# A change to a kernel

A Trainium2 kernel in Tile for eight cores. Each change is traced through the code before it is run; then its result is given, and at the end why.

## The inputs

From the reference program:

~~~python
kernel_name = 'mk_conv_preact_d2_conv_nchw48_2c24cf'
~~~

The reference program's inputs, by name, type and shape, before any split over the cores:

~~~text
x: bfloat16 [2, 48, 512, 512]
L0_conv_qkv_w: bfloat16 [144, 48, 1, 1]
L0_conv_dw_w: bfloat16 [144, 1, 3, 3]
L0_conv_proj_w: bfloat16 [48, 48, 1, 1]
L0_conv_temperature: bfloat16 [8, 1, 1]
L1_conv_down_w: bfloat16 [48, 48, 5]
L1_conv_down_b: bfloat16 [48]
L1_conv_right_w: bfloat16 [48, 48, 5]
L1_conv_right_b: bfloat16 [48]
L1_conv_left_w: bfloat16 [48, 48, 5]
L1_conv_left_b: bfloat16 [48]
~~~

## The kernel

This version passes the check below.

~~~python
import numpy as np
from concourse import mybir, bass
from concourse.libnrt import PhysicalAddress, get_dma_mask_from_physical, logical_to_physical_core_id
from concourse.kernels.custom_comms.mesh import tile_mesh_allgather_device, tile_mesh_alltoall_device
BF = mybir.dt.bfloat16
F32 = mybir.dt.float32
ALU = mybir.AluOpType
ACTF = mybir.ActivationFunctionType
AX = mybir.AxisListType
GROUPS = [list(range(8))]
W = 16
NR = 64
def input_shard_spec():
    return {}
def _bf(a):
    import ml_dtypes
    return np.ascontiguousarray(a).astype(ml_dtypes.bfloat16)
def _consts(nc):
    c = {}
    sel = np.zeros((9, 64, 100), np.float32)
    for ni in range(2):
        for nj in range(2):
            for i in range(4):
                for j in range(4):
                    o = (ni * 2 + nj) * 16 + i * 4 + j
                    for dr in range(3):
                        for ds in range(3):
                            sel[dr * 3 + ds, o, (4 * ni + i + dr) * 10 + 4 * nj + j + ds] = 1
    c["sel"] = nc.inline_tensor(_bf(sel), name="c_sel")
    m1 = np.zeros((128, 48), np.float32)
    for p in range(112):
        if p < 48 or p >= 64:
            ch = p % 64
            m1[p, (ch // 3) * 3:(ch // 3) * 3 + 3] = 1.0 / 48
    c["m1"] = nc.inline_tensor(m1, name="c_m1")
    m2 = np.zeros((96, 96), np.float32)
    for p in range(96):
        for q in range(96):
            if (p % 48) // 3 == (q % 48) // 3:
                m2[p, q] = 1.0 / 48
    c["m2"] = nc.inline_tensor(m2, name="c_m2")
    el = np.zeros((48, 113), np.float32)
    oh = np.zeros((48, 113), np.float32)
    for p in range(48):
        el[p, p] = 1
        el[p, 64 + p] = 1
        oh[p, 48] = 1
        oh[p, 112] = 1
    c["el"] = nc.inline_tensor(el, name="c_el")
    c["oh"] = nc.inline_tensor(oh, name="c_oh")
    c["i96f"] = nc.inline_tensor(np.eye(96, dtype=np.float32), name="c_i96f")
    c["i96"] = nc.inline_tensor(_bf(np.eye(128)[:, :96]), name="c_i96")
    ones = np.ones((34, 514), np.float32)
    ones[:, 0] = 0
    ones[:, 513] = 0
    c["ones"] = nc.inline_tensor(_bf(ones), name="c_ones")
    st = np.zeros((128, 2, 2, 96), np.float32)
    for cp in range(2):
        for rp in range(2):
            for ch in range(48):
                st[cp * 48 + ch, cp, rp, rp * 48 + ch] = 1
    c["st"] = nc.inline_tensor(_bf(st), name="c_st")
    mk = np.ones((8, 128, 4), np.float32)
    mk[0, :, 0] = 0
    mk[7, :, 1] = 0
    mk[:, :, 2] = 1 - mk[:, :, 1]
    c["mk"] = nc.inline_tensor(mk, name="c_mk")
    return c
def _phys(arm, rank):
    base = arm.logical - arm.logical % 8
    return logical_to_physical_core_id(base + rank, arm.node_id_4, trn_type="TRN2")
def _engines(src, dst, n):
    m = get_dma_mask_from_physical(src, dst)
    es = [e for e in range(16) if m >> e & 1]
    assert len(es) >= n
    return sum(1 << e for e in es[:n])
def _pass(cc, k):
    return cc.remote_sem_update_broadcast(cc.sems[k]).ins.remote_sem_inc()
def _ring_send(tc, cc, plans):
    for arm in tc.SwitchCoreId([mybir.EngineType.Pool], n=512):
        r = arm.logical % 8
        for dst, src, shift, sem, n in plans:
            pd = _phys(arm, (r + shift) % 8)
            pa = PhysicalAddress.from_phys(pd)
            cc.remote_dma(dst, src, remote_sem=sem, pid=pa.pnc, routing_id=pa.rid,
                          dma_engine_mask=_engines(arm.pa.phys, pd, n))
def _rsqrt_affine(nc, pool, s, eps, P, ab, tag):
    t = pool.tile([P, 2], F32, name="rs_" + tag)
    nc.vector.tensor_tensor(out=t[:, 0:1], in0=s[:, 0:1], in1=s[:, 0:1], op=ALU.mult)
    nc.vector.tensor_tensor(out=t[:, 1:2], in0=s[:, 1:2], in1=t[:, 0:1], op=ALU.subtract)
    nc.vector.tensor_scalar(out=t[:, 1:2], in0=t[:, 1:2], scalar1=0.0, scalar2=eps, op0=ALU.max, op1=ALU.add)
    nc.scalar.activation(out=t[:, 0:1], in_=t[:, 1:2], func=ACTF.Sqrt)
    nc.vector.reciprocal(out=ab[:, 0:1], in_=t[:, 0:1])
    nc.vector.scalar_tensor_tensor(out=ab[:, 1:2], in0=s[:, 0:1], scalar=-1.0, in1=ab[:, 0:1],
                                   op0=ALU.mult, op1=ALU.mult)
def _stats_allreduce(tc, pool, pp, raw, P, mavg, PO, tag):
    nc = tc.nc
    mine = pool.tile([128, 2], F32, name="sm_" + tag)
    every = pool.tile([128, 8, 2], F32, name="se_" + tag)
    nc.vector.memset(mine[:], 0.0)
    nc.vector.tensor_copy(out=mine[0:P, 0:1], in_=raw[0:P, 0:1])
    nc.vector.scalar_tensor_tensor(out=mine[0:P, 1:2], in0=raw[0:P, 0:1], scalar=raw[0:P, 0:1], in1=raw[0:P, 1:2],
                                   op0=ALU.mult, op1=ALU.add)
    tile_mesh_allgather_device(tc, every[:], mine[:], "R p f -> S p R f", replica_groups=GROUPS)
    ps = pp.tile([128, 512], F32, name="ps")
    K = mavg.shape[0]
    nc.tensor.matmul(ps[0:PO, 0:16], lhsT=mavg[:], rhs=every[0:K].rearrange("p r k -> p (r k)"), start=True, stop=True)
    s = pool.tile([PO, 2], F32, name="ss_" + tag)
    nc.vector.tensor_reduce(out=s[:], in_=ps[0:PO, 0:16].rearrange("p (r k) -> p k r", k=2), axis=AX.X, op=ALU.add)
    return s
KB_X, KB_Y, KB_BAND, KB_XP, KB_QK, KB_VST, KB_SQ = 0, 35072, 71936, 90368, 103168, 115456, 121600
KB_H4, KB_U, KB_XC, KB_SM = 133888, 150272, 175360, 191744
KB_A = (0, 41280)
KB_W = (82560, 99072)
KB_SB, KB_O1, KB_DP = 115584, 156544, 189312
NA = 160
def kernel(tc, ins, outs):
    nc = tc.nc
    out = outs[0]
    C = _consts(nc)
    pid = nc.partition_id()
    spid = nc.sync.partition_id()
    E = {"C": C, "pid": pid, "spid": spid, "out": out}
    E["gath"] = [[nc.dram_tensor(f"gath{b}{a}", [2, 48, 64, 512], BF) for a in range(4)] for b in range(2)]
    E["x1d"] = nc.dram_tensor("x1d", [2, 96, NR, 256], BF)
    E["hrd"] = [nc.dram_tensor(f"hrd{b}", [96, W, 256], BF) for b in range(2)]
    E["vd"] = nc.dram_tensor("vd", [2, 2, 24, 16, 4, 512], BF)
    E["od"] = nc.dram_tensor("od", [2, 48, 16, 2048], BF)
    E["xts"] = [nc.dram_tensor(f"xts{b}", [8, 96, 32 * 64], BF) for b in range(2)]
    E["xtr"] = [nc.dram_tensor(f"xtr{b}", [8, 96, 32 * 64], BF) for b in range(2)]
    with tc.sbuf_pool(name="const", bufs=1) as cp, tc.sbuf_pool(name="arena", bufs=1) as ar, \
            tc.psum_pool(name="pp", bufs=6) as pp, tc.psum_pool(name="pg", bufs=1) as pg:
        E.update(cp=cp, ar=ar, pp=pp, pg=pg)
        mk = cp.tile([128, 4], F32, name="mk")
        E["mk"] = mk
        xp0 = _load_x(tc, ins, 0, E, KB_X)
        nc.scalar.dma_start(out=mk[:], in_=C["mk"][bass.ds(pid, 1)].rearrange("o p f -> (o p) f"))
        _mask_x(tc, E, xp0)
        _setup_a(tc, ins, E)
        raw = _bn(tc, E, xp0, 0, 113)
        w1 = [_gn1(tc, E, raw, 0)]
        _setup_b(tc, ins, E)
        g = _conv(tc, E, 0, xp0, w1[0], lambda pr: _reload_x(tc, ins, 1, E, xp0, pr))
        _run(g, 22)
        xs1 = _load_s(tc, ins, 1, E, KB_H4)
        _setup_c(tc, ins, E)
        _run(g, 44)
        raw = _bn(tc, E, xs1, 1, 112)
        _run(g, 30)
        w1.append(_gn1(tc, E, raw, 1))
        _run(g, 10)
        _setup_e(tc, ins, E)
        _run(g, 30)
        _setup_d(tc, ins, E)
        _run(g)
        p = _post(tc, ins, E, 0)
        _run(p, 1)
        g = _conv(tc, E, 1, xp0, w1[1], None)
        _run(g, 50)
        _run(p, 1)
        _merge(g, 126, p, 200)
        _run(g)
        _masked(tc, E)
        p = _post(tc, ins, E, 1)
        _run(p, 1)
        g0 = _l1(tc, E, 0)
        _run(g0, 10)
        _run(p, 1)
        _merge(g0, 110, p, 200)
        g1 = _l1(tc, E, 1)
        _run(g0, SKEW - 120)
        _merge(g1, 1, g0, 1)
SKEW = 160
def _run(g, n=1 << 30):
    for _ in range(n):
        if next(g, g) is g:
            return False
    return True
def _merge(a, na, b, nb):
    la, lb, acc = True, True, 0.0
    both = na == nb
    k = 0
    while lb or (both and la):
        if la and (both or k < na):
            la = _run(a, 1)
        k += 1
        acc += nb / na
        while lb and (acc >= 1 or not la or (not both and k >= na)):
            lb = _run(b, 1)
            acc -= 1
            if both:
                break
def _ld(E, nc, shape, dt, src, name, pool=None, eng=None, **kw):
    t = (pool or E["cp"]).tile(shape, dt, name=name, **kw)
    (eng or nc.sync).dma_start(out=t[:], in_=src)
    return t
def _load_x(tc, ins, b, E, off):
    nc = tc.nc
    x, pid, C = ins["x"], E["pid"], E["C"]
    t = E["ar"].tile([113, 34, 514], BF, name="xpad", offset=off)
    r0 = pid * 64
    q = nc.sync
    for k in range(2):
        q.dma_start(out=t[0:48, 1 + 16 * k:17 + 16 * k, 1:513], in_=x[b, :, bass.ds(r0 + 16 * k, 16), :])
        q.dma_start(out=t[64:112, 1 + 16 * k:17 + 16 * k, 1:513], in_=x[b, :, bass.ds(r0 + 32 + 16 * k, 16), :])
    q.dma_start(out=t[49:64, 0:32, 1:513], in_=x[b, 0:15, 0:32, :])
    q.dma_start(out=t[49:64, 32:34, 1:513], in_=x[b, 0:15, 0:2, :])
    q.dma_start(out=t[48:49, :, :], in_=C["ones"][:].unsqueeze(0))
    q.dma_start(out=t[112:113, :, :], in_=C["ones"][:].unsqueeze(0))
    q.dma_start(out=t[0:48, 0:1, 1:513], in_=x[b, :, bass.ds((pid * 64 + 511) % 512, 1), :])
    q.dma_start(out=t[64:112, 33:34, 1:513], in_=x[b, :, bass.ds((pid * 64 + 64) % 512, 1), :])
    q.dma_start(out=t[0:48, 33:34, 1:513], in_=x[b, :, bass.ds(r0 + 32, 1), :])
    q.dma_start(out=t[64:112, 0:1, 1:513], in_=x[b, :, bass.ds(r0 + 31, 1), :])
    return t
def _reload_x(tc, ins, b, E, t, pr):
    nc = tc.nc
    x, pid = ins["x"], E["pid"]
    r0 = pid * 64
    q = nc.sync
    a, n = ((1, 7), (8, 8), (16, 8), (24, 10))[pr]
    m = n - (pr == 3)
    q.dma_start(out=t[0:48, a:a + n, 1:513], in_=x[b, :, bass.ds(r0 + a - 1, n), :])
    q.dma_start(out=t[64:112, a:a + m, 1:513], in_=x[b, :, bass.ds(r0 + 31 + a, m), :])
    if pr == 0:
        q.dma_start(out=t[0:48, 0:1, 1:513], in_=x[b, :, bass.ds((pid * 64 + 511) % 512, 1), :])
        q.dma_start(out=t[64:112, 0:1, 1:513], in_=x[b, :, bass.ds(r0 + 31, 1), :])
        nc.vector.tensor_scalar(out=t[0:49, 0, :], in0=t[0:49, 0, :], scalar1=E["mk"][0:49, 0:1], scalar2=None, op0=ALU.mult)
    if pr == 3:
        q.dma_start(out=t[64:112, 33:34, 1:513], in_=x[b, :, bass.ds((pid * 64 + 64) % 512, 1), :])
        nc.vector.tensor_scalar(out=t[64:113, 33, :], in0=t[64:113, 33, :], scalar1=E["mk"][64:113, 1:2], scalar2=None,
                                op0=ALU.mult)
def _mask_x(tc, E, t):
    nc, mk = tc.nc, E["mk"]
    for c in (0, 513):
        nc.gpsimd.memset(t[0:113, :, c:c + 1], 0.0)
    nc.vector.tensor_scalar(out=t[0:49, 0, :], in0=t[0:49, 0, :], scalar1=mk[0:49, 0:1], scalar2=None, op0=ALU.mult)
    nc.vector.tensor_scalar(out=t[64:113, 33, :], in0=t[64:113, 33, :], scalar1=mk[64:113, 1:2], scalar2=None, op0=ALU.mult)
def _load_s(tc, ins, b, E, off):
    nc = tc.nc
    x, pid = ins["x"], E["pid"]
    t = E["ar"].tile([112, 32, 512], BF, name="xs1", offset=off)
    nc.sync.dma_start(out=t[0:48], in_=x[b, :, bass.ds(pid * 64, 32), :])
    nc.sync.dma_start(out=t[64:112], in_=x[b, :, bass.ds(pid * 64 + 32, 32), :])
    nc.sync.dma_start(out=t[48:64], in_=x[b, 0:16, 0:32, :])
    return t
def _bn(tc, E, t, b, P):
    nc = tc.nc
    bs = E["cp"].tile([P, 32, 6], F32, name="bs")
    for k in range(32):
        nc.vector.bn_stats(out=bs[:, k, :], in_=t[:, 1 + k, 1:513] if P == 113 else t[:, k, :])
    raw = E["cp"].tile([P, 2], F32, name=f"raw{b}")
    nc.vector.bn_aggr(out=raw[:], in_=bs[:].rearrange("p a s -> p (a s)"))
    return raw
def _setup_a(tc, ins, E):
    nc = tc.nc
    C, cp = E["C"], E["cp"]
    q = nc.scalar
    E["m1"] = _ld(E, nc, [128, 48], F32, C["m1"][:], "m1", eng=q)
    wt = cp.tile([48, 144], BF, name="wt")
    E["wtf"] = cp.tile([48, 144], F32, name="wtf")
    q.dma_start(out=wt[:], in_=ins["L0_conv_qkv_w"][:].rearrange("o c a b -> c (o a b)"))
    nc.vector.tensor_copy(out=E["wtf"][:], in_=wt[:])
    E["el"] = _ld(E, nc, [48, 113], F32, C["el"][:], "el", eng=q)
    E["oh"] = _ld(E, nc, [48, 113], F32, C["oh"][:], "oh", eng=q)
def _gn1(tc, E, raw, b):
    nc = tc.nc
    cp, pp = E["cp"], E["pp"]
    s1 = _stats_allreduce(tc, cp, pp, raw, 112, E["m1"], 48, f"g1{b}")
    ab = cp.tile([48, 2], F32, name="ab1")
    _rsqrt_affine(nc, cp, s1, 1e-5, 48, ab, "g1")
    L = cp.tile([48, 113], F32, name="L")
    nc.vector.tensor_scalar(out=L[:], in0=E["el"][:], scalar1=ab[:, 0:1], scalar2=None, op0=ALU.mult)
    nc.vector.scalar_tensor_tensor(out=L[:], in0=E["oh"][:], scalar=ab[:, 1:2], in1=L[:], op0=ALU.mult, op1=ALU.add)
    ps = pp.tile([128, 512], F32, name="ps")
    nc.tensor.matmul(ps[0:113, 0:144], lhsT=L[:], rhs=E["wtf"][:], start=True, stop=True)
    w1 = cp.tile([113, 144], BF, name=f"w1{b}")
    nc.vector.tensor_copy(out=w1[:], in_=ps[0:113, 0:144])
    return w1
def _setup_b(tc, ins, E):
    nc = tc.nc
    C, cp, ar, pp = E["C"], E["cp"], E["ar"], E["pp"]
    q = nc.scalar
    dwt = cp.tile([9, 144], BF, name="dwt")
    q.dma_start(out=dwt[:], in_=ins["L0_conv_dw_w"][:].rearrange("o a h w -> (a h w) o"))
    band = ar.tile([100, 144, 64], BF, name="band", offset=KB_BAND)
    sel = _ld(E, nc, [9, 64, 100], BF, C["sel"][:], "sel", pool=ar, offset=KB_Y, eng=q)
    for o0 in range(0, 64, 3):
        n = min(3, 64 - o0)
        ps = pp.tile([128, 512], F32, name="ps")
        for j in range(n):
            nc.tensor.matmul(ps[0:100, j * 144:(j + 1) * 144], lhsT=sel[:, o0 + j, :], rhs=dwt[:], start=True, stop=True)
        dst = band[:, :, o0:o0 + n].rearrange("k c o -> k o c")
        srcp = ps[0:100, 0:144 * n].rearrange("k (o c) -> k o c", o=n)
        if (o0 // 3) % 3 == 0:
            nc.vector.tensor_copy(out=dst, in_=srcp)
        else:
            nc.scalar.copy(out=dst, in_=srcp)
    E["band"] = band
    E["onesb"] = cp.tile([128, 1], BF, name="onesb")
    nc.gpsimd.memset(E["onesb"][:], 1.0)
def _setup_c(tc, ins, E):
    nc = tc.nc
    C, cp, ar, pp = E["C"], E["cp"], E["ar"], E["pp"]
    q = nc.sync
    E["i96"] = _ld(E, nc, [128, 96], BF, C["i96"][:], "i96", eng=q)
    E["st"] = _ld(E, nc, [128, 2, 2, 96], BF, C["st"][:], "st", eng=q)
    E["m2"] = _ld(E, nc, [96, 96], F32, C["m2"][:], "m2", eng=q)
    E["i96f"] = _ld(E, nc, [96, 96], F32, C["i96f"][:], "i96f", eng=q)
    pw = cp.tile([128, 96], BF, name="pw")
    nc.gpsimd.memset(pw[:], 0.0)
    for h in range(2):
        q.dma_start(out=pw[48 * h:48 * h + 48, 48 * h:48 * h + 48],
                    in_=ins["L0_conv_proj_w"][:].rearrange("o c a b -> c (o a b)"))
    E["pw"] = pw
    E["onesf"] = cp.tile([96, 96], F32, name="onesf")
    nc.gpsimd.memset(E["onesf"][:], 1.0)
    tmpb = cp.tile([96, 8], BF, name="tmpb")
    q.dma_start(out=tmpb[:], in_=ins["L0_conv_temperature"][:].rearrange("h a b -> (a b) h").broadcast_to([96, 8]))
    E["temp"] = cp.tile([96, 8], F32, name="temp")
    nc.gpsimd.tensor_copy(out=E["temp"][:], in_=tmpb[:])
    E["lw"], E["bias"] = [], []
    E["ab2"] = [cp.tile([96, 2], F32, name=f"ab2_{b}") for b in range(2)]
def _setup_d(tc, ins, E):
    nc, ar = tc.nc, E["ar"]
    E["h4"] = ar.tile([128, 4, 2048], BF, name="h4", offset=KB_H4)
    nc.vector.memset(E["h4"][96:128], 0.0)
    E["xc"] = ar.tile([128, 2, 8, 2, 256], BF, name="xc", offset=KB_XC)
    nc.vector.memset(E["xc"][96:128], 0.0)
def _setup_e(tc, ins, E):
    nc = tc.nc
    cp, ar, pp = E["cp"], E["ar"], E["pp"]
    q = nc.sync
    for n, nm in enumerate(("down", "right", "left")):
        bt = cp.tile([96, 1], BF, name="bb_" + nm)
        bf = cp.tile([96, 1], F32, name="bf_" + nm)
        for h in range(2):
            q.dma_start(out=bt[48 * h:48 * h + 48, :], in_=ins[f"L1_conv_{nm}_b"][:].unsqueeze(1))
        nc.gpsimd.tensor_copy(out=bf[:], in_=bt[:])
        E["bias"].append(bf)
        lw = cp.tile([128, 3, 96], BF, name="lw_" + nm)
        nc.gpsimd.memset(lw[96:128], 0.0)
        wl = _ld(E, nc, [48, 48, 5], BF, ins[f"L1_conv_{nm}_w"][:], "wl", pool=ar, offset=KB_SM + 1152, eng=q)
        mt = ar.tile([48, 3, 2, 2, 48], BF, name="mt", offset=KB_SM)
        nc.vector.memset(mt[:], 0.0)
        for d in range(3):
            for po in range(2):
                for pi in range(2):
                    k = 2 + 2 * (d - 1) + pi - po
                    if 0 <= k < 5:
                        nc.scalar.copy(out=mt[:, d, po, pi, :], in_=wl[:, :, k])
        ps = pp.tile([128, 512], F32, name="ps")
        for d in range(3):
            for po in range(2):
                nc.tensor.matmul(ps[0:96, (d * 2 + po) * 48:(d * 2 + po + 1) * 48],
                                 lhsT=mt[:, d, po].rearrange("o a c -> o (a c)"), rhs=E["i96"][0:48, 0:48],
                                 start=True, stop=True)
        nc.vector.tensor_copy(out=lw[0:96].rearrange("p d o -> p (d o)"), in_=ps[0:96, 0:288])
        E["lw"].append(lw)
class _Ev:
    def __init__(self, nc, pat):
        self.nc, self.pat, self.k = nc, pat, 0
    def __call__(self, dst, src):
        c = self.pat[self.k % len(self.pat)]
        self.k += 1
        if c == "D":
            self.nc.vector.tensor_copy(out=dst, in_=src)
        else:
            self.nc.scalar.copy(out=dst, in_=src)
def _conv(tc, E, b, xpad, w1, reload):
    nc = tc.nc
    ar, pp, pg = E["ar"], E["pp"], E["pg"]
    xap = xpad[:]
    gA = pg.tile([96, 512], F32, name="gA")
    gB = pg.tile([96, 512], F32, name="gB")
    E["g"] = (gA, gB)
    def gslot(h):
        return gA[:, h * 96:(h + 1) * 96] if h < 5 else gB[:, (h - 5) * 96:(h - 4) * 96]
    ev = _Ev(nc, "DAADADADA")
    band, vd = E["band"], E["vd"]
    sqs = {}
    def norms(pr):
        if pr < 0:
            return
        s = sqs[pr]
        nc.vector.tensor_tensor(out=s[:, 0:2], in0=s[:, 0:2], in1=s[:, 2:4], op=ALU.add)
        nc.vector.tensor_tensor(out=s[:, 0], in0=s[:, 0], in1=s[:, 1], op=ALU.add)
        for h in range(16):
            nc.tensor.matmul(gB[:, 288 + h:289 + h], lhsT=s[:, 0, 6 * h:6 * h + 6, :].rearrange("p c i -> p (c i)"),
                             rhs=E["onesb"][:], start=False, stop=pr == 3 and h == 15)
    for pr in range(4):
        y = ar.tile([100, 128, 144], BF, name="y", offset=KB_Y)
        for half in range(2):
            xp = ar.tile([113, 32, 100], BF, name="xp", bufs=2, offset=KB_XP)
            src = bass.AP(tensor=xap.tensor, offset=xap.offset + 8 * pr * 514 + 8 * 32 * half,
                          ap=[xap.ap[0], [8, 32], [514, 10], [1, 10]])
            nc.vector.tensor_copy(out=xp[:].rearrange("p j (r s) -> p j r s", s=10), in_=src)
            for j0 in range(0, 32, 3):
                n = min(3, 32 - j0)
                ps = [pp.tile([128, 512], F32, name="ps") for _ in range(2)]
                for j in range(n):
                    for g in range(2):
                        nc.tensor.matmul(ps[g][0:100, j * 144:(j + 1) * 144], lhsT=xp[64 * g:64 * g + 49, j0 + j, :],
                                         rhs=w1[64 * g:64 * g + 49, :], start=True, stop=True)
                for g in range(2):
                    j1 = 64 * g + 32 * half + j0
                    ev(y[:, j1:j1 + n, :].rearrange("k j c -> k (j c)"), ps[g][0:100, 0:144 * n])
                yield
        if reload:
            reload(pr)
        norms(pr - 1)
        qk = ar.tile([128, 4, 96, 16], BF, name="qk", offset=KB_QK)
        for c0 in range(0, 96, 8):
            ps = pp.tile([128, 512], F32, name="ps")
            for j in range(8):
                nc.tensor.matmul(ps[:, j * 64:(j + 1) * 64], lhsT=y[:, :, c0 + j], rhs=band[:, c0 + j, :],
                                 start=True, stop=True)
            ev(qk[:, :, c0:c0 + 8, :].rearrange("p n c i -> p c n i"), ps[:].rearrange("p (c n i) -> p c n i", c=8, n=4))
            yield
        vst = ar.tile([128, 24, 128], BF, name="vst", offset=KB_VST)
        for k0 in range(0, 24, 4):
            ps = pp.tile([128, 512], F32, name="ps")
            for j in range(4):
                for s in range(2):
                    ch = 96 + 24 * s + k0 + j
                    nc.tensor.matmul(ps[64 * s:64 * s + 64, j * 128:(j + 1) * 128], lhsT=band[:, ch, :],
                                     rhs=y[:, :, ch], start=True, stop=True)
            ev(vst[:, k0:k0 + 4, :].rearrange("p k j -> p (k j)"), ps[:])
            yield
        for s in range(2):
            for n in range(4):
                p0 = 64 * s + 16 * n
                nc.scalar.dma_start(out=vd[b, s, :, :, n, pr * 128:(pr + 1) * 128].rearrange("k i f -> i k f"),
                                  in_=vst[p0:p0 + 16])
        sq = ar.tile([128, 4, 96, 16], BF, name="sq", offset=KB_SQ)
        sqs[pr] = sq
        for n in range(4):
            first = pr == 0 and n == 0
            last = pr == 3 and n == 3
            if n < 3:
                nc.gpsimd.tensor_tensor(out=sq[:, n], in0=qk[:, n], in1=qk[:, n], op=ALU.mult)
            else:
                nc.scalar.activation(out=sq[:, n], in_=qk[:, n], func=ACTF.Square)
            for h in range(8):
                nc.tensor.matmul(gslot(h), lhsT=qk[:, n, 6 * h:6 * h + 6, :].rearrange("p c i -> p (c i)"),
                                 rhs=qk[:, n, 48 + 6 * h:54 + 6 * h, :].rearrange("p c i -> p (c i)"),
                                 start=first and h in (0, 5), stop=last and h == 4)
            yield
    norms(3)
    yield
def _post(tc, ins, E, b):
    nc = tc.nc
    cp, ar, pp = E["cp"], E["ar"], E["pp"]
    x, pid = ins["x"], E["pid"]
    gA, gB = E["g"]
    gm = ar.tile([96, 784], F32, name="gm", offset=KB_SM)
    nc.vector.tensor_copy(out=gm[:, 0:480], in_=gA[:, 0:480])
    nc.scalar.copy(out=gm[:, 480:784], in_=gB[:, 0:304])
    ge = ar.tile([96, 8, 784], F32, name="ge", offset=KB_U)
    tile_mesh_allgather_device(tc, ge[:], gm[:], "R p f -> S p R f", replica_groups=GROUPS)
    yield
    gs = ar.tile([96, 784], F32, name="gs", offset=KB_SM + 3136)
    nc.vector.tensor_reduce(out=gs[:], in_=ge[:].rearrange("p r f -> p f r"), axis=AX.X, op=ALU.add)
    rn = cp.tile([96, 16], F32, name="rn")
    nc.scalar.activation(out=rn[:], in_=gs[:, 768:784], func=ACTF.Sqrt)
    nc.vector.tensor_scalar(out=rn[:], in0=rn[:], scalar1=1e-12, scalar2=None, op0=ALU.max)
    nc.vector.reciprocal(out=rn[:], in_=rn[:])
    nc.vector.tensor_tensor(out=rn[:, 0:8], in0=rn[:, 0:8], in1=E["temp"][:], op=ALU.mult)
    dk = ar.tile([96, 8, 96], F32, name="dk", offset=KB_SM)
    nc.vector.tensor_tensor(out=dk[:], in0=E["i96f"][:].unsqueeze(1).broadcast_to([96, 8, 96]),
                            in1=rn[:, 8:16].unsqueeze(2).broadcast_to([96, 8, 96]), op=ALU.mult)
    lg = gs[:, 0:768].rearrange("p (h f) -> p h f", h=8)
    for k in range(2):
        ps = pp.tile([128, 512], F32, name="ps")
        nc.tensor.matmul(ps[0:96, 0:384], lhsT=E["onesf"][:], rhs=dk[:, 4 * k:4 * k + 4, :].rearrange("p h f -> p (h f)"),
                         start=True, stop=True)
        nc.vector.tensor_tensor(out=gs[:, 384 * k:384 * k + 384], in0=ps[0:96, 0:384],
                                in1=gs[:, 384 * k:384 * k + 384], op=ALU.mult)
    nc.vector.tensor_tensor(out=lg, in0=lg, in1=rn[:, 0:8].unsqueeze(2).broadcast_to([96, 8, 96]), op=ALU.mult)
    mx = cp.tile([96, 8], F32, name="mx")
    nc.vector.tensor_reduce(out=mx[:], in_=lg, axis=AX.X, op=ALU.max)
    nc.vector.tensor_tensor(out=lg, in0=lg, in1=mx[:].unsqueeze(2).broadcast_to([96, 8, 96]), op=ALU.subtract)
    nc.scalar.activation(out=lg, in_=lg, func=ACTF.Exp)
    sm = cp.tile([96, 8], F32, name="smx")
    nc.vector.tensor_reduce(out=sm[:], in_=lg, axis=AX.X, op=ALU.add)
    nc.vector.reciprocal(out=sm[:], in_=sm[:])
    at = ar.tile([96, 8, 96], BF, name="at", offset=KB_SM)
    nc.vector.tensor_tensor(out=at[:], in0=lg, in1=sm[:].unsqueeze(2).broadcast_to([96, 8, 96]), op=ALU.mult)
    att = ar.tile([128, 8, 96], BF, name="att", offset=KB_SM + 6272)
    nc.vector.memset(att[96:128], 0.0)
    for k in range(2):
        ps = pp.tile([128, 512], F32, name="ps")
        for j in range(4):
            nc.tensor.matmul(ps[0:96, j * 96:(j + 1) * 96], lhsT=at[:, 4 * k + j, :], rhs=E["i96"][0:96], start=True, stop=True)
        nc.vector.tensor_copy(out=att[0:96, 4 * k:4 * k + 4, :].rearrange("p h f -> p (h f)"), in_=ps[0:96, 0:384])
    od, vd = E["od"], E["vd"]
    ev = _Ev(nc, "DA")
    h4 = E["h4"]
    yield
    for h in range(8):
        vh, oh_ = h4[:, h % 2], h4[0:96, 2 + h % 2]
        nc.sync.dma_start(out=vh[0:96], in_=vd[b, h // 4, (h % 4) * 6:(h % 4) * 6 + 6].rearrange("k i n f -> (k i) (n f)"))
        for n in range(4):
            ps = pp.tile([128, 512], F32, name="ps")
            nc.tensor.matmul(ps[0:96, :], lhsT=att[:, h, :], rhs=vh[:, 512 * n:512 * n + 512], start=True, stop=True)
            ev(oh_[:, 512 * n:512 * n + 512], ps[0:96, :])
            yield
        nc.scalar.dma_start(out=od[b, 6 * h:6 * h + 6].rearrange("c i f -> (c i) f"), in_=oh_)
    bs2 = cp.tile([96, 32, 6], F32, name="bs")
    x1v = E["x1d"][b].rearrange("p (k s) f -> p k s f", s=8)
    xtv = E["xts"][b][:].rearrange("s p (a k t) -> a p s k t", a=4, k=8)
    nbs = 0
    for i2 in range(2):
        for ni in range(2):
            a = 2 * ni + i2
            xc = E["xc"][:, ni]
            xca = E["xc"][0:96, ni]
            for ip in range(2):
                i = 2 * i2 + ip
                xr = ar.tile([96, 8, 512], BF, name="xr", bufs=2, offset=KB_U)
                xsrc = x[b].rearrange("c (k s) w -> c k s w", s=8)[:, bass.ds(pid * 8, 8), 4 * ni + i, :]
                nc.sync.dma_start(out=xr[0:48], in_=xsrc)
                nc.sync.dma_start(out=xr[48:96, :, 0:511], in_=xsrc[:, :, 1:512])
                xra = xr[:]
                for j2 in range(2):
                    kp = (i2 * 8 + ni * 4 + ip * 2 + j2) % 8
                    pt = h4[:, kp // 2, 1024 * (kp % 2):1024 * (kp % 2) + 1024]
                    for jp in range(2):
                        nc.sync.dma_start(out=pt[48 * jp:48 * jp + 48],
                                          in_=od[b, :, i * 4 + j2 * 2 + jp, ni * 1024:(ni + 1) * 1024])
                    for nj in range(2):
                        rhs = bass.AP(tensor=xra.tensor, offset=xra.offset + 4 * nj + 2 * j2,
                                      ap=[xra.ap[0], [512, 4], [2048, 2], [8, 64]])
                        dst = bass.AP(tensor=xca.tensor, offset=xca.offset + ip * 256 + 2 * nj + j2,
                                      ap=[xca.ap[0], [512, 4], [2048, 2], [4, 64]])
                        ps = pp.tile([128, 512], F32, name="ps")
                        nc.tensor.matmul(ps[0:96, :], lhsT=E["pw"][:], rhs=pt[:, 512 * nj:512 * nj + 512],
                                         start=True, stop=nj == 1)
                        srcp = ps[0:96, :].rearrange("p (a g w) -> p a g w", a=4, g=2)
                        if nj == 0:
                            nc.tensor.matmul(ps[0:96, :], lhsT=E["i96"][0:96], rhs=rhs, start=False, stop=True)
                            nc.scalar.copy(out=dst, in_=srcp)
                        else:
                            nc.vector.tensor_tensor(out=dst, in0=srcp, in1=rhs, op=ALU.add)
                        yield
            nc.scalar.dma_start(out=x1v[:, :, 4 * ni + 2 * i2:4 * ni + 2 * i2 + 2, :], in_=xc[0:96])
            xt = ar.tile([96, 8, 8, 64], BF, name="xt", offset=KB_U + 16384)
            for k in range(0, 8, 2):
                for cpar in range(2):
                    ps = pp.tile([128, 512], F32, name="ps")
                    for rp in range(2):
                        nc.tensor.matmul(ps[0:96, :], lhsT=E["st"][:, cpar, rp, :], rhs=xc[:, k:k + 2, rp, :],
                                         start=rp == 0, stop=rp == 1)
                    dst = xt[:, :, k:k + 2, :].rearrange("p s q (w t) -> p q s w t", t=2)[:, :, :, :, cpar]
                    srcp = ps[0:96, :].rearrange("p (q s w) -> p q s w", q=2, s=8)
                    for qq in range(2):
                        ev(dst[:, qq], srcp[:, qq])
                    nc.vector.bn_stats(out=bs2[:, nbs, :], in_=xc[0:96, k + cpar].rearrange("p a f -> p (a f)"))
                    nbs += 1
                    yield
            nc.scalar.dma_start(out=xtv[a], in_=xt[:])
    raw2 = cp.tile([96, 2], F32, name="raw2")
    nc.vector.bn_aggr(out=raw2[:], in_=bs2[:].rearrange("p a s -> p (a s)"))
    s2 = _stats_allreduce(tc, cp, pp, raw2, 96, E["m2"], 96, f"g2{b}")
    _rsqrt_affine(nc, cp, s2, 1e-5, 96, E["ab2"][b], "g2")
    hrd = E["hrd"][b]
    with tc.collective(replica_groups=GROUPS, shared_outs=[hrd[:]], sems=2) as cc:
        ps_ = _pass(cc, 1)
        _ring_send(tc, cc, [(hrd[:], E["x1d"][b, :, 64 - W:64, :], 1, cc.sems[0], 8)])
        cc.wait_inc(cc.sems[0], 8, acquire=[hrd[:]])
        cc.wait_inc(cc.sems[1], ps_, acquire=[hrd[:]])
    tile_mesh_alltoall_device(tc, E["xtr"][b][:].rearrange("s p f -> (s p f)"), E["xts"][b][:].rearrange("s p f -> (s p f)"),
                              "R (S c) -> S (R c)", replica_groups=GROUPS)
def _masked(tc, E):
    nc = tc.nc
    E["lwm"], E["bm"] = [], []
    mk = E["mk"]
    for n, col in ((0, 0), (0, 1), (1, 0), (2, 1)):
        t = E["cp"].tile([128, 3, 96], BF, name=f"lwm{n}{col}")
        nc.gpsimd.tensor_scalar(out=t[:], in0=E["lw"][n][:], scalar1=mk[:, col:col + 1], scalar2=None, op0=ALU.mult)
        u = E["cp"].tile([96, 1], F32, name=f"bm{n}{col}")
        nc.gpsimd.tensor_tensor(out=u[:], in0=E["bias"][n][:], in1=mk[0:96, col:col + 1], op=ALU.mult)
        E["lwm"].append(t)
        E["bm"].append(u)
def _l1(tc, E, b):
    nc = tc.nc
    ar, pp = E["ar"], E["pp"]
    lw, bias, lwm, bm, mk = E["lw"], E["bias"], E["lwm"], E["bm"], E["mk"]
    ab2, x1d, i96 = E["ab2"][b], E["x1d"], E["i96"]
    def step(wt, bi, state, outap, inap):
        pa = pp.tile([128, 512], F32, name="ps")
        pb = pp.tile([128, 512], F32, name="ps")
        nb = 256 - NA
        for d in range(3):
            nc.tensor.matmul(pa[0:96, 0:NA], lhsT=wt[:, d, :], rhs=state(d, NA), start=d == 0, stop=d == 2)
        nc.vector.scalar_tensor_tensor(out=outap(0, NA, 96), in0=pa[0:96, 0:NA], scalar=bi[:, 0:1], in1=inap(0, NA, 96),
                                       op0=ALU.add, op1=ALU.add)
        nc.tensor.matmul(pb[0:96, 0:nb], lhsT=i96[:], rhs=inap(NA, nb, 128), start=True, stop=False)
        for d in range(3):
            nc.tensor.matmul(pb[0:96, 0:nb], lhsT=wt[:, d, :], rhs=state(NA + d, nb), start=False, stop=d == 2)
        nc.scalar.activation(out=outap(NA, nb, 96), in_=pb[0:96, 0:nb], func=ACTF.Identity, bias=bi[:, 0:1], scale=1.0)
    def row(t, r):
        return lambda o, n: t[:, r, o:o + n]
    def rowx(t, r):
        return lambda o, n, p: t[0:p, r, 1 + o:1 + o + n]
    def col(t, r):
        return lambda o, n: t[:, o:o + n, r]
    def colx(t, r):
        return lambda o, n, p: t[0:p, 1 + o:1 + o + n, r]
    def pad(t, n):
        nc.vector.memset(t[96:128, 0:n], 0.0)
    aff = dict(scalar1=ab2[:, 0:1], scalar2=ab2[:, 1:2], op0=ALU.mult, op1=ALU.add)
    WU = ar.tile([128, W, 258], BF, name=f"WU{b}", offset=KB_W[b])
    pad(WU, W)
    nc.gpsimd.memset(WU[0:96, :, 0:1], 0.0)
    nc.gpsimd.memset(WU[0:96, :, 257:258], 0.0)
    nc.sync.dma_start(out=WU[0:96, :, 1:257], in_=E["hrd"][b][:])
    nc.vector.tensor_scalar(out=WU[0:96, :, 1:257], in0=WU[0:96, :, 1:257], **aff)
    S = ar.tile([128, 65, 258], BF, name=f"S{b}", offset=KB_A[b])
    pad(S, 65)
    nc.gpsimd.memset(S[0:96, :, 0:1], 0.0)
    nc.gpsimd.memset(S[0:96, :, 257:258], 0.0)
    for k in range(4):
        nc.sync.dma_start(out=S[0:96, 1 + 16 * k:17 + 16 * k, 1:257], in_=x1d[b, :, 16 * k:16 * k + 16, :])
        for q in range(2):
            r = 1 + 16 * k + 8 * q
            nc.vector.tensor_scalar(out=S[0:96, r:r + 8, 1:257], in0=S[0:96, r:r + 8, 1:257], **aff)
    for t in range(1, W):
        step(lw[0], bias[0], row(WU, t - 1), rowx(WU, t), rowx(WU, t))
        yield
    step(lwm[0], bm[0], row(WU, W - 1), rowx(S, 1), rowx(S, 1))
    yield
    EU = ar.tile([128, W, 258], BF, name=f"EU{b}", offset=KB_W[b] + 8256)
    DP = ar.tile([128, 258], BF, name=f"DP{b}", offset=KB_DP + 544 * b)
    pad(EU, W)
    pad(DP, 258)
    for t in range(1, 64):
        step(lw[0], bias[0], row(S, t), rowx(S, t + 1), rowx(S, t + 1))
        if t == W:
            with tc.collective(replica_groups=GROUPS, shared_outs=[EU[0:96]], sems=2) as cc:
                ps_ = _pass(cc, 1)
                _ring_send(tc, cc, [(EU[0:96], S[0:96, 1:1 + W, :], -1, cc.sems[0], 8)])
                cc.wait_inc(cc.sems[0], 8, acquire=[EU[0:96]])
                cc.wait_inc(cc.sems[1], ps_, acquire=[EU[0:96]])
        yield
    t1 = ar.tile([96, 256], BF, name=f"t1{b}", offset=KB_W[b])
    nc.vector.tensor_scalar(out=t1[:], in0=S[0:96, 64, 1:257], scalar1=mk[0:96, 2:3], scalar2=None, op0=ALU.mult)
    nc.vector.scalar_tensor_tensor(out=S[0:96, 63, 1:257], in0=S[0:96, 63, 1:257], scalar=mk[0:96, 1:2], in1=t1[:],
                                   op0=ALU.mult, op1=ALU.add)
    for t in range(W - 2, -1, -1):
        step(lw[0], bias[0], row(EU, t + 1), rowx(EU, t), rowx(EU, t))
        yield
    with tc.collective(replica_groups=GROUPS, shared_outs=[DP[0:96]], sems=2) as cc:
        ps_ = _pass(cc, 1)
        _ring_send(tc, cc, [(DP[0:96], S[0:96, 64, :], 1, cc.sems[0], 8)])
        cc.wait_inc(cc.sems[0], 8, acquire=[DP[0:96]])
        cc.wait_inc(cc.sems[1], ps_, acquire=[DP[0:96]])
    SB = ar.tile([96, 8, 32, 80], BF, name="SB", offset=KB_SB)
    nc.gpsimd.memset(SB[:, 0, :, 0:16], 0.0)
    ev = _Ev(nc, "AD")
    def turn(q):
        for cpar in range(2):
            ps = pp.tile([128, 512], F32, name="ps")
            for rp in range(2):
                nc.tensor.matmul(ps[0:96, :], lhsT=E["st"][:, cpar, rp, :],
                                 rhs=S[:, 2 * q + rp:2 * q + rp + 3:2, 1:257], start=rp == 0, stop=rp == 1)
            dst = SB[:, :, q:q + 2, 16:80].rearrange("p s q (w t) -> p q s w t", t=2)[:, :, :, :, cpar]
            srcp = ps[0:96, :].rearrange("p (q s w) -> p q s w", q=2, s=8)
            for qq in range(2):
                ev(dst[:, qq], srcp[:, qq])
        nc.gpsimd.tensor_copy(out=SB[:, 1:8, q:q + 2, 0:16], in_=SB[:, 0:7, q:q + 2, 64:80])
    for t in range(64, -1, -1):
        src = row(EU, 0) if t == 64 else row(S, t + 1)
        wt, bi = (lwm[1], bm[1]) if t == 63 else (lw[0], bias[0])
        step(wt, bi, src, rowx(S, t), (lambda o, n, p: DP[0:p, 1 + o:1 + o + n]) if t == 0 else rowx(S, t))
        if t % 4 == 0 and t < 64:
            turn(t // 2)
        yield
    V = ar.tile([128, 258, 80], BF, name=f"V{b}", offset=KB_A[b])
    nc.vector.memset(V[96:128], 0.0)
    nc.gpsimd.memset(V[0:96, 0, :], 0.0)
    nc.gpsimd.memset(V[0:96, 257, :], 0.0)
    tile_mesh_alltoall_device(tc, V[0:96, 1:257, :].rearrange("p (r q) t -> p r (q t)", r=8),
                              SB[:].rearrange("p s q t -> p s (q t)"), replica_groups=GROUPS)
    yield
    for t in range(1, 80):
        wt, bi = (lwm[2], bm[2]) if t == 16 else (lw[1], bias[1])
        step(wt, bi, col(V, t - 1), colx(V, t), colx(V, t))
        if t == 1:
            RS = ar.tile([96, W, 258], BF, name=f"RS{b}", offset=KB_W[b])
            E2 = ar.tile([128, W, 258], BF, name=f"E2{b}", offset=KB_W[b] + 8256)
            pad(E2, W)
        if 16 <= t < 16 + W:
            nc.gpsimd.tensor_copy(out=RS[:, t - 16, :], in_=V[0:96, :, t])
        if t == 16 + W:
            with tc.collective(replica_groups=GROUPS, shared_outs=[E2[0:96]], sems=2) as cc:
                ps_ = _pass(cc, 1)
                _ring_send(tc, cc, [(E2[0:96], RS[:], -1, cc.sems[0], 8)])
                cc.wait_inc(cc.sems[0], 8, acquire=[E2[0:96]])
                cc.wait_inc(cc.sems[1], ps_, acquire=[E2[0:96]])
        yield
    O = ar.tile([96, 4, 64, 64], BF, name=f"O{b}", offset=KB_O1 if b else KB_SB)
    for r in range(8):
        nc.sync.dma_start(out=O[:, :, 8 * r:8 * r + 8, :].rearrange("p a k t -> p a (k t)"),
                          in_=E["xtr"][b][r].rearrange("p (a f) -> p a f", a=4))
    for t in range(W - 2, -1, -1):
        step(lw[2], bias[2], row(E2, t + 1), rowx(E2, t), rowx(E2, t))
        yield
    for t in range(79, 15, -1):
        wt, bi = (lwm[3], bm[3]) if t == 79 else (lw[2], bias[2])
        step(wt, bi, row(E2, 0) if t == 79 else col(V, t + 1), colx(V, t), colx(V, t))
        if t % 16 == 0:
            k = t - 16
            for a in range(4):
                (nc.vector if k == 0 and a < 3 else nc.gpsimd).tensor_tensor(
                    out=O[:, a, :, k:k + 16], in0=O[:, a, :, k:k + 16], in1=V[0:96, 1 + a:257:4, t:t + 16], op=ALU.add)
        yield
    ov = E["out"][b].rearrange("c (m a t) w -> a t c m w", a=4, t=2)
    for a0 in range(0, 4, 2):
        gath = E["gath"][b][a0:a0 + 2]
        with tc.collective(replica_groups=GROUPS, shared_outs=[g[:] for g in gath], sems=2) as cc:
            ps_ = _pass(cc, 1)
            for arm in tc.SwitchCoreId([mybir.EngineType.Pool], n=512):
                r = arm.logical % 8
                pd = _phys(arm, 0)
                pa = PhysicalAddress.from_phys(pd)
                for a in range(2):
                    for rp in range(2):
                        cc.remote_dma(gath[a][rp, :, :, 64 * r:64 * r + 64], O[48 * rp:48 * rp + 48, a0 + a],
                                      remote_sem=cc.sems[0], pid=pa.pnc, routing_id=pa.rid,
                                      dma_engine_mask=get_dma_mask_from_physical(arm.pa.phys, pd))
                if r == 0:
                    tot = sum(bin(get_dma_mask_from_physical(_phys(arm, k), pd)).count("1") for k in range(8))
                    cc.wait_inc(cc.sems[0], 4 * tot, acquire=[g[:] for g in gath])
            cc.wait_inc(cc.sems[1], ps_, acquire=[g[:] for g in gath])
        with tc.If(E["spid"] == 0):
            for a in range(2):
                for rp in range(2):
                    nc.sync.dma_start(out=ov[a0 + a, rp], in_=gath[a][rp])
        yield
~~~

## The check

Each version is built for the chip and then run in the instruction-level simulator with its race detector on. The run must end, and the outputs must be finite and agree with the reference within bounds. A version can fail by a data race, a semaphore race, a deadlock, NaN or inf, wrong values, a read of memory that it has not written, or a refusal by the build. The simulator fills memory that was never written with NaN and refuses most reads of bytes that still belong to an earlier tile. Tile gives a tile its slot at its first write; tiles of one tag take their slots in the order in which the code first writes them, while other ready work may be reordered; a deadlock over slots is found when the kernel is built.

## Change 1, to the kernel above

~~~diff
--- before.py
+++ after.py
@@ -93,7 +93,7 @@
     nc.vector.reciprocal(out=ab[:, 0:1], in_=t[:, 0:1])
     nc.vector.scalar_tensor_tensor(out=ab[:, 1:2], in0=s[:, 0:1], scalar=-1.0, in1=ab[:, 0:1],
                                    op0=ALU.mult, op1=ALU.mult)
-def _stats_allreduce(tc, pool, pp, raw, P, mavg, PO, tag):
+def _stats_gather(tc, pool, raw, P, tag):
     nc = tc.nc
     mine = pool.tile([128, 2], F32, name="sm_" + tag)
     every = pool.tile([128, 8, 2], F32, name="se_" + tag)
@@ -102,6 +102,9 @@
     nc.vector.scalar_tensor_tensor(out=mine[0:P, 1:2], in0=raw[0:P, 0:1], scalar=raw[0:P, 0:1], in1=raw[0:P, 1:2],
                                    op0=ALU.mult, op1=ALU.add)
     tile_mesh_allgather_device(tc, every[:], mine[:], "R p f -> S p R f", replica_groups=GROUPS)
+    return every
+def _stats_reduce(tc, pool, pp, every, mavg, PO, tag):
+    nc = tc.nc
     ps = pp.tile([128, 512], F32, name="ps")
     K = mavg.shape[0]
     nc.tensor.matmul(ps[0:PO, 0:16], lhsT=mavg[:], rhs=every[0:K].rearrange("p r k -> p (r k)"), start=True, stop=True)
@@ -112,7 +115,7 @@
 KB_H4, KB_U, KB_XC, KB_SM = 133888, 150272, 175360, 191744
 KB_A = (0, 41280)
 KB_W = (82560, 99072)
-KB_SB, KB_O1, KB_DP = 115584, 156544, 189312
+KB_SB, KB_O1, KB_DP = 115584, 156544, 199552
 NA = 160
 def kernel(tc, ins, outs):
     nc = tc.nc
@@ -138,38 +141,42 @@
         _mask_x(tc, E, xp0)
         _setup_a(tc, ins, E)
         raw = _bn(tc, E, xp0, 0, 113)
-        w1 = [_gn1(tc, E, raw, 0)]
+        _run(raw, 32)
+        w1 = [_gn1(tc, E, next(raw), 0)]
         _setup_b(tc, ins, E)
-        g = _conv(tc, E, 0, xp0, w1[0], lambda pr: _reload_x(tc, ins, 1, E, xp0, pr))
-        _run(g, 22)
-        xs1 = _load_s(tc, ins, 1, E, KB_H4)
-        _setup_c(tc, ins, E)
-        _run(g, 44)
-        raw = _bn(tc, E, xs1, 1, 112)
-        _run(g, 30)
-        w1.append(_gn1(tc, E, raw, 1))
-        _run(g, 10)
-        _setup_e(tc, ins, E)
-        _run(g, 30)
-        _setup_d(tc, ins, E)
-        _run(g)
-        p = _post(tc, ins, E, 0)
-        _run(p, 1)
-        g = _conv(tc, E, 1, xp0, w1[1], None)
-        _run(g, 50)
-        _run(p, 1)
-        _merge(g, 126, p, 200)
-        _run(g)
-        _masked(tc, E)
-        p = _post(tc, ins, E, 1)
-        _run(p, 1)
-        g0 = _l1(tc, E, 0)
-        _run(g0, 10)
-        _run(p, 1)
-        _merge(g0, 110, p, 200)
+        ET = mybir.EngineType
+        with tc.manual_schedule(engines={ET.PE, ET.Activation, ET.DVE, ET.Pool}):
+            g = _conv(tc, E, 0, xp0, w1[0], lambda pr: _reload_x(tc, ins, 1, E, xp0, pr))
+            _run(g, 22)
+            xs1 = _load_s(tc, ins, 1, E, KB_H4)
+            _setup_c(tc, ins, E)
+            _run(g, 22)
+            raw = _bn(tc, E, xs1, 1, 112)
+            _merge(g, 44, raw, 32)
+            stat = _gn1(tc, E, next(raw), 1, True)
+            _run(g, 22)
+            w1.append(stat())
+            _setup_e(tc, ins, E)
+            _run(g, 22)
+            _setup_d(tc, ins, E)
+            _run(g)
+            p = _post(tc, ins, E, 0)
+            _run(p, 1)
+            g = _conv(tc, E, 1, xp0, w1[1], None)
+            _run(g, 60)
+            _merge(g, 100, p, PN)
+            _run(g)
+            _masked(tc, E)
+            q = _post(tc, ins, E, 1)
+            _run(q, 1)
+            g0 = _l1(tc, E, 0)
+            _run(g0, 30)
+            _run(p)
+            _merge(g0, 120, q, 400)
         g1 = _l1(tc, E, 1)
-        _run(g0, SKEW - 120)
+        _run(g0, SKEW - 150)
         _merge(g1, 1, g0, 1)
+PN = 114
 SKEW = 160
 def _run(g, n=1 << 30):
     for _ in range(n):
@@ -177,19 +184,19 @@
             return False
     return True
 def _merge(a, na, b, nb):
-    la, lb, acc = True, True, 0.0
-    both = na == nb
-    k = 0
-    while lb or (both and la):
-        if la and (both or k < na):
-            la = _run(a, 1)
-        k += 1
-        acc += nb / na
-        while lb and (acc >= 1 or not la or (not both and k >= na)):
-            lb = _run(b, 1)
-            acc -= 1
-            if both:
-                break
+    if na == 1 and nb == 1:
+        la = lb = True
+        while la or lb:
+            la = la and _run(a, 1)
+            lb = lb and _run(b, 1)
+        return
+    done = 0
+    for k in range(1, na + 1):
+        _run(a, 1)
+        while done * na < k * nb:
+            done += 1
+            if not _run(b, 1):
+                done = nb
 def _ld(E, nc, shape, dt, src, name, pool=None, eng=None, **kw):
     t = (pool or E["cp"]).tile(shape, dt, name=name, **kw)
     (eng or nc.sync).dma_start(out=t[:], in_=src)
@@ -248,9 +255,10 @@
     bs = E["cp"].tile([P, 32, 6], F32, name="bs")
     for k in range(32):
         nc.vector.bn_stats(out=bs[:, k, :], in_=t[:, 1 + k, 1:513] if P == 113 else t[:, k, :])
+        yield
     raw = E["cp"].tile([P, 2], F32, name=f"raw{b}")
     nc.vector.bn_aggr(out=raw[:], in_=bs[:].rearrange("p a s -> p (a s)"))
-    return raw
+    yield raw
 def _setup_a(tc, ins, E):
     nc = tc.nc
     C, cp = E["C"], E["cp"]
@@ -262,10 +270,17 @@
     nc.vector.tensor_copy(out=E["wtf"][:], in_=wt[:])
     E["el"] = _ld(E, nc, [48, 113], F32, C["el"][:], "el", eng=q)
     E["oh"] = _ld(E, nc, [48, 113], F32, C["oh"][:], "oh", eng=q)
-def _gn1(tc, E, raw, b):
+def _gn1(tc, E, raw, b, split=False):
     nc = tc.nc
     cp, pp = E["cp"], E["pp"]
-    s1 = _stats_allreduce(tc, cp, pp, raw, 112, E["m1"], 48, f"g1{b}")
+    every = _stats_gather(tc, cp, raw, 112, f"g1{b}")
+    def finish():
+        return _gn1_finish(tc, E, every, b)
+    return finish if split else finish()
+def _gn1_finish(tc, E, every, b):
+    nc = tc.nc
+    cp, pp = E["cp"], E["pp"]
+    s1 = _stats_reduce(tc, cp, pp, every, E["m1"], 48, f"g1{b}")
     ab = cp.tile([48, 2], F32, name="ab1")
     _rsqrt_affine(nc, cp, s1, 1e-5, 48, ab, "g1")
     L = cp.tile([48, 113], F32, name="L")
@@ -407,7 +422,6 @@
                 yield
         if reload:
             reload(pr)
-        norms(pr - 1)
         qk = ar.tile([128, 4, 96, 16], BF, name="qk", offset=KB_QK)
         for c0 in range(0, 96, 8):
             ps = pp.tile([128, 512], F32, name="ps")
@@ -416,6 +430,7 @@
                                  start=True, stop=True)
             ev(qk[:, :, c0:c0 + 8, :].rearrange("p n c i -> p c n i"), ps[:].rearrange("p (c n i) -> p c n i", c=8, n=4))
             yield
+        norms(pr - 1)
         vst = ar.tile([128, 24, 128], BF, name="vst", offset=KB_VST)
         for k0 in range(0, 24, 4):
             ps = pp.tile([128, 512], F32, name="ps")
@@ -460,15 +475,18 @@
     yield
     gs = ar.tile([96, 784], F32, name="gs", offset=KB_SM + 3136)
     nc.vector.tensor_reduce(out=gs[:], in_=ge[:].rearrange("p r f -> p f r"), axis=AX.X, op=ALU.add)
+    yield
     rn = cp.tile([96, 16], F32, name="rn")
     nc.scalar.activation(out=rn[:], in_=gs[:, 768:784], func=ACTF.Sqrt)
     nc.vector.tensor_scalar(out=rn[:], in0=rn[:], scalar1=1e-12, scalar2=None, op0=ALU.max)
     nc.vector.reciprocal(out=rn[:], in_=rn[:])
+    yield
     nc.vector.tensor_tensor(out=rn[:, 0:8], in0=rn[:, 0:8], in1=E["temp"][:], op=ALU.mult)
     dk = ar.tile([96, 8, 96], F32, name="dk", offset=KB_SM)
     nc.vector.tensor_tensor(out=dk[:], in0=E["i96f"][:].unsqueeze(1).broadcast_to([96, 8, 96]),
                             in1=rn[:, 8:16].unsqueeze(2).broadcast_to([96, 8, 96]), op=ALU.mult)
     lg = gs[:, 0:768].rearrange("p (h f) -> p h f", h=8)
+    yield
     for k in range(2):
         ps = pp.tile([128, 512], F32, name="ps")
         nc.tensor.matmul(ps[0:96, 0:384], lhsT=E["onesf"][:], rhs=dk[:, 4 * k:4 * k + 4, :].rearrange("p h f -> p (h f)"),
@@ -477,15 +495,18 @@
                                 in1=gs[:, 384 * k:384 * k + 384], op=ALU.mult)
     nc.vector.tensor_tensor(out=lg, in0=lg, in1=rn[:, 0:8].unsqueeze(2).broadcast_to([96, 8, 96]), op=ALU.mult)
     mx = cp.tile([96, 8], F32, name="mx")
+    yield
     nc.vector.tensor_reduce(out=mx[:], in_=lg, axis=AX.X, op=ALU.max)
     nc.vector.tensor_tensor(out=lg, in0=lg, in1=mx[:].unsqueeze(2).broadcast_to([96, 8, 96]), op=ALU.subtract)
     nc.scalar.activation(out=lg, in_=lg, func=ACTF.Exp)
+    yield
     sm = cp.tile([96, 8], F32, name="smx")
     nc.vector.tensor_reduce(out=sm[:], in_=lg, axis=AX.X, op=ALU.add)
     nc.vector.reciprocal(out=sm[:], in_=sm[:])
     at = ar.tile([96, 8, 96], BF, name="at", offset=KB_SM)
     nc.vector.tensor_tensor(out=at[:], in0=lg, in1=sm[:].unsqueeze(2).broadcast_to([96, 8, 96]), op=ALU.mult)
     att = ar.tile([128, 8, 96], BF, name="att", offset=KB_SM + 6272)
+    yield
     nc.vector.memset(att[96:128], 0.0)
     for k in range(2):
         ps = pp.tile([128, 512], F32, name="ps")
@@ -495,6 +516,7 @@
     od, vd = E["od"], E["vd"]
     ev = _Ev(nc, "DA")
     h4 = E["h4"]
+    nc.vector.memset(att[96:128], 0.0)
     yield
     for h in range(8):
         vh, oh_ = h4[:, h % 2], h4[0:96, 2 + h % 2]
@@ -505,6 +527,8 @@
             ev(oh_[:, 512 * n:512 * n + 512], ps[0:96, :])
             yield
         nc.scalar.dma_start(out=od[b, 6 * h:6 * h + 6].rearrange("c i f -> (c i) f"), in_=oh_)
+    for _ in range(8):
+        yield
     bs2 = cp.tile([96, 32, 6], F32, name="bs")
     x1v = E["x1d"][b].rearrange("p (k s) f -> p k s f", s=8)
     xtv = E["xts"][b][:].rearrange("s p (a k t) -> a p s k t", a=4, k=8)
@@ -560,7 +584,10 @@
             nc.scalar.dma_start(out=xtv[a], in_=xt[:])
     raw2 = cp.tile([96, 2], F32, name="raw2")
     nc.vector.bn_aggr(out=raw2[:], in_=bs2[:].rearrange("p a s -> p (a s)"))
-    s2 = _stats_allreduce(tc, cp, pp, raw2, 96, E["m2"], 96, f"g2{b}")
+    every = _stats_gather(tc, cp, raw2, 96, f"g2{b}")
+    for _ in range(12):
+        yield
+    s2 = _stats_reduce(tc, cp, pp, every, E["m2"], 96, f"g2{b}")
     _rsqrt_affine(nc, cp, s2, 1e-5, 96, E["ab2"][b], "g2")
     hrd = E["hrd"][b]
     with tc.collective(replica_groups=GROUPS, shared_outs=[hrd[:]], sems=2) as cc:
@@ -568,6 +595,7 @@
         _ring_send(tc, cc, [(hrd[:], E["x1d"][b, :, 64 - W:64, :], 1, cc.sems[0], 8)])
         cc.wait_inc(cc.sems[0], 8, acquire=[hrd[:]])
         cc.wait_inc(cc.sems[1], ps_, acquire=[hrd[:]])
+    yield "tail"
     tile_mesh_alltoall_device(tc, E["xtr"][b][:].rearrange("s p f -> (s p f)"), E["xts"][b][:].rearrange("s p f -> (s p f)"),
                               "R (S c) -> S (R c)", replica_groups=GROUPS)
 def _masked(tc, E):
~~~

### Trace

1. Hunks, in diff order.
- `_stats_allreduce` splits into `_stats_gather` (tiles `sm_`, `se_`, allgather) and `_stats_reduce` (PSUM tag `ps`, tile `ss_`).
- `KB_DP` moves from 189312 to 199552.
- `kernel`: `raw` becomes a generator; the middle runs under `tc.manual_schedule` over four engines; run counts change; `_run(p)` appears after `_run(g0, 30)`; the second post generator is named `q`.
- `PN = 114`; `_merge` is rewritten.
- `_bn` yields 32 times, then yields `raw`.
- `_gn1` gains `split` and `_gn1_finish`.
- `_conv`: `norms(pr - 1)` moves behind the twelve `qk` groups.
- `_post`: six new yields and a second memset of `att[96:128]` before `h4` use, eight idle yields, stats gather followed by twelve yields, and `yield "tail"` before the alltoall.

2. Stats split. `every` is returned by `_stats_gather` and read as `rhs=every[0:K]` in `_stats_reduce`. All of `mine` is memset first, so all 128 rows of `every` arrive. Shapes are unchanged: K=128 for `m1`, 96 for `m2`. Closed by the passed argument.

3. Space. `att` is 8·96·2 = 1536 bytes at 191744+6272 = 198016, ending at 199552. `DP0` takes 199552..200068 and `DP1` 200096..200612, so no overlap with `att`. The arena top grows from 199552 to 200612.
The const pool, rounded to 32 bytes a tile: mk 32, wt 288, m1 192, wtf 576, el 480, oh 480, bs 768, three raw 96, sm 128, se 256, ss 128, rs 64, ab1 32, L 480, w1 576, dwt 288, onesb 32 gives 4896. Then i96 192, st 768, m2 384, i96f 384, pw 192, onesf 384, tmpb and temp 64, ab2 64, bb and bf 192, lw 1728, rn/mx/smx 128, lwm 2304, bm 128 gives 6912. Total 11808. With 200640 for the arena this is 212448. The Trainium skill's SBUF page puts usable space at about 208 KiB; a few hundred bytes remain. It fits on the printed tiles.

4. `_bn` as a generator. `_run(raw, 32)` consumes the 32 bn_stats yields; `next(raw)` then runs bn_aggr and returns the tile. For batch 1, `_merge(g, 44, raw, 32)` runs `raw` exactly 32 times (`done*44 < k*32`, at k=44 done reaches 32), and `next(raw)` gives the tile. Values reach `_gn1` correctly.

5. `_gn1` split. `stat` closes over `every`; `w1.append(stat())` is called before `_conv(tc, E, 1, xp0, w1[1], None)`. No read of `w11` precedes its write.

6. `norms` move. At pr=1, `sqs[0]` is read after the `qk` loop and before `sq` of pr=1 takes the single slot. For pr=0 it returns at once. For pr=3 the last call stays `norms(3)`. The matmuls into `gB[:, 288+h]` use `start=False`, and the group's `start` in `gB` comes at pr=0, h=5, earlier on the same PE queue. The Trainium skill's PSUM page says matmuls complete in program order, so the accumulation is kept.

7. Yield counts. `_conv` gives 4·(22+12+6+4)+1 = 177. For batch 0 the runs before the final `_run(g)` are 22+22+44+22+22 = 132, short of 177. For batch 1, 60+100 = 160, also live throughout.
`_post` yields: #1 after the gm allgather; #2 gs, #3 rn, #4 dk, #5 mx, #6 Exp, #7 att, #8 before the heads; 8·4 = 32 more reach #40; eight idle reach #48; the four (i2, ni) blocks give 4·(8+8) = 64 and reach #112; the twelve after the stats gather are #113..#124; "tail" is #125.

8. How far does `p` go before `_l1`? `_run(p, 1)` reaches #1. `_merge(g, 100, p, PN)`: at k=1 `done*100 < 114` lets done go to 2, at k=50 done is 57, and at k=100 it stops at 114. So `p` stands at #115, the third of the twelve idle yields. Traced so far: xc, x1d, xts, raw2, and the stats gather. Not yet traced: `_stats_reduce`, `_rsqrt_affine(nc, cp, s2, 1e-5, 96, E["ab2"][b], "g2")`, and the `hrd` collective.

9. What do the lines after it need? `_run(g)`, `_masked`, `q = _post(tc, ins, E, 1)`, `_run(q, 1)` do not touch `p`. Then `g0 = _l1(tc, E, 0)` and `_run(g0, 30)` come, and only afterwards `_run(p)`.
The first trip of `g0` executes, before any yield: `nc.sync.dma_start(out=WU[0:96, :, 1:257], in_=E["hrd"][b][:])`, then `tensor_scalar(... **aff)` with `scalar1=ab2[:, 0:1], scalar2=ab2[:, 1:2]`, and the same `aff` on all of `S`.
For b=0, who wrote `hrd0` and `ab2_0`? `ab2_0` is only created in `_setup_c`; its sole writers are the reciprocal and scalar_tensor_tensor in `_rsqrt_affine` called from `p`. `hrd0` is written only by `_ring_send` in `p`. Both are traced later. Could Tile's dependency tracking repair this? Dependencies follow the order of tracing, so a later write becomes a write-after-read successor, never the producer. The DMA on sync lies outside the manually scheduled engines, but its order against `hrd0` is likewise set by tracing.
So `hrd0` is loaded before the neighbour's rows land, and `ab2_0` is read before any write has given it contents, on every core and every schedule.

10. Remaining places. The second `att` memset touches only rows 96 to 127, after the transposed copies, so it is harmless. `q`'s `gm` and `ge` at KB_SM and KB_U come after `p`'s readers and writers of those regions have been traced. `SB` at 115584..156544 overlaps `h4`, and its memset comes after g0's yield 94 (15+1+63+15); with `q` advanced 400/120 per g0 step from step 30, `q` ends near g0 step 68, earlier. The new `_merge` for `(g1, 1, g0, 1)` alternates until both end.

11. Forecast. Steps 8 and 9 give a certain ordering fault: `_l1(0)` consumes `ab2_0` and `hrd0` ahead of their only writers. It should appear as a read of never-written memory, whether reported at the tile with no contents yet or at the DRAM buffer. NaN flowing on from it would be a later form of the same fault; a tight space sum is the lesser risk.

Verdict before the run: it reads memory that it has not written, or goes out of bounds (chance of passing: 4 in 100).

### Result

The version deadlocked.

~~~text
concourse.bass_interp.DeadlockException: Deadlock detected!
Tile SB_13116 (needed by I-13117, InstMemset from kernel.py::686) is waiting for a slot of tag 'offset=115584 bytes=40960 bufs=1 align_bytes=32' of pool 'arena' (bufs=1); live tiles on the bytes of that tag's free slots: O0_12270.
Tile V1_16851 (needed by I-16853, InstMemset from kernel.py::708) is waiting for a slot of tag 'offset=41280 bytes=41280 bufs=1 align_bytes=32' of pool 'arena' (bufs=1); live tiles on the bytes of that tag's free slots: S1_9443.
Tile ps_13426 (needed by I-13428, InstMatmult from kernel.py::622) is waiting for a slot of tag 'ps' (without tag= or offset=, a tile's tag is its name) of pool 'pp' (bufs=6); all of that tag's slots are held by ps_13217, ps_13222, ps_13316, ps_13321, ps_13415, ps_13420.
If the tiles on a line above must be live at the same time, raise bufs= for their tag or give some of them another tag.
If tiles on the same bytes must be live at the same time, give one of them other bytes, for example with offset= or a larger ring window.
Core 0, ins I-13221, InstTensorCopy from kernel.py::381 deadlocked waiting for instruction I-13220, InstTensorCopy from kernel.py::383 to complete in instruction I-13221
Core 0, ins I-13226, InstTensorCopy from kernel.py::381 deadlocked waiting for instruction I-13225, InstTensorCopy from kernel.py::383 to complete in instruction I-13226
Core 0, ins I-13227, InstTensorCopy from kernel.py::698 deadlocked waiting for instruction I-13226, InstTensorCopy from kernel.py::381 to complete in instruction I-13227
Core 0, ins I-13227, InstTensorCopy from kernel.py::698 deadlocked waiting for instruction I-13221, InstTensorCopy from kernel.py::381 to complete in instruction I-13227
Core 0, ins I-13227, InstTensorCopy from kernel.py::698 deadlocked waiting for instruction I-13225, InstTensorCopy from kernel.py::383 to complete in instruction I-13227
[cut]
~~~

## Trying a fix

SB_13116 is SB1, first written in g1's call 95 (15+1+63+15 yields come first). The change raises g0's real lead to 30+120+10 = 160, because the new `_merge` no longer stops when the second generator ends; before, 10+54+40 = 104. So g0 is in call 254: O0_12270, first written in call 240, is earlier on the bytes from 115584 and lives until call 320. Three `turn` pairs, ps_13217 to ps_13420, wait for SB1 and hold all six `ps` slots; ps_13426 gets none, so neither generator advances; V1 waits for S1. O0 needs bytes apart from SB1. KB_O1 is free then and keeps the new lead; O1 comes only in g1's call 240. Separately, step 9's early read of `ab2_0` and `hrd0` needs `p` at "tail": 1+124 yields.

~~~diff
--- before.py
+++ after.py
@@ -177,5 +177,5 @@
         _run(g0, SKEW - 150)
         _merge(g1, 1, g0, 1)
-PN = 114
+PN = 124
 SKEW = 160
 def _run(g, n=1 << 30):
@@ -727,5 +727,5 @@
                 cc.wait_inc(cc.sems[1], ps_, acquire=[E2[0:96]])
         yield
-    O = ar.tile([96, 4, 64, 64], BF, name=f"O{b}", offset=KB_O1 if b else KB_SB)
+    O = ar.tile([96, 4, 64, 64], BF, name=f"O{b}", offset=KB_O1)
     for r in range(8):
         nc.sync.dma_start(out=O[:, :, 8 * r:8 * r + 8, :].rearrange("p a k t -> p a (k t)"),
~~~

O0 now occupies 156544 to 189312, clear of SB1's end at 156544 and of both DP tiles; O0 ends at g0's call 320, before O1 begins. With PN = 124, `ab2_0` and `hrd0` are written before g0 starts, and the alltoall still follows g0's call 30. The arena top stays 200612. The remaining risk is a second fault in the manually ordered part, or the thin space margin of a few hundred bytes. Chance of passing: 77 in 100.

The patched version passed the check.

The run confirms that the two hunks together pass; neither was tested alone, so the effect of `PN` by itself is not proven, and the patched version was not run on a chip. The patch cures the fault: O0 leaves SB1's bytes, and `p` passes both writers before `g0` reads. The lead of 160 calls and the late alltoall stay. Given up are ten steps of `p` that were left for after `g0`'s call 30.

## Why change 1 failed

Two rules decide the case. Of tiles placed by offset on overlapping bytes, each waits for the last use of those that the code writes earlier, so SB1 waits for O0. The other is in the check's text: tiles of one tag are first written in the order of the code. So `g0`'s next `step` cannot take a `ps` slot ahead of the blocked turns, and O0 is never finished.

Before the change the lag was 104 calls. Counted in alternating pairs, SB1 (pairs 95 to 160) preceded O0 (pair 136). O0 then waited for SB1, a wait that held no `ps` slot, so both generators could go on.

The second fault has its own rule: a dependency follows the order of tracing, so a writer traced after a reader never becomes its producer. `ab2_0` and `hrd0` need their writers traced before `g0`'s first call.

On a chip. The build stops while the instructions are being ordered, so no program exists and nothing reaches a chip.

The trace in hindsight. No step traced O0 against SB1. Step 10 closed the last loop with "the new `_merge` for `(g1, 1, g0, 1)` alternates until both end" and did not recount the lag. The removed `while lb or (both and la)` and the new `for k in range(1, na + 1)` were the place to do so. Step 3 added up sizes but did not follow lifetimes at 115584.

Steps 8 and 9 recount correctly. That second fault is in the printed code, but the build stopped first, so its outcome was never seen in a run. Step 11's error was to forecast it as the outcome and to leave out a deadlock over slots. The patched version has neither fault.

To carry over. When a change alters how two interleaved generators advance, recount the lag between them and replay each fixed-offset tile's first write and last read in trace order. Where such lifetimes cross, check whether the blocked side holds slots of a shared tag that the other side needs to finish.
